# A change to a kernel

A Trainium2 kernel in raw Bass. Each change is traced through the code before it is run; then its result is given, and at the end why.

## The inputs

From the reference program:

~~~python
kernel_name = 'mk_audio_tower_d1_tok_audfeat512_r4_ed8c6d'
~~~

The reference program's inputs, by name, type and shape:

~~~text
x: float32 [64, 375, 128]
L0_tok_W_in: float32 [4, 128, 128]
L0_tok_b_in: float32 [4, 128]
L0_tok_W_out: float32 [4, 128, 128]
L0_tok_b_out: float32 [4, 128]
L0_tok_core_diag: float32 [5, 128]
L0_attn_Q: float32 [8, 128, 128]
L0_attn_V: float32 [8, 128, 16]
L0_ffn_gate_w: float32 [8, 128]
L0_ffn_w1: float32 [8, 512, 128]
L0_ffn_w2: float32 [8, 128, 512]
L0_ffn_w3: float32 [8, 512, 128]
L0_ffn_sw1: float32 [512, 128]
L0_ffn_sw2: float32 [128, 512]
~~~

## The kernel

This version passes the check below. Parts that the changes do not touch are left out, as marked.

~~~python
from contextlib import ExitStack
import concourse.bass as bass
from concourse import mybir
F32 = mybir.dt.float32
BF16 = mybir.dt.bfloat16
I32 = mybir.dt.int32
U32 = mybir.dt.uint32
ALU = mybir.AluOpType
ACT = mybir.ActivationFunctionType
AX = mybir.AxisListType
D = 128
BATCH = 64
FRAMES = 374
TOK = FRAMES // 2
PAIRS = BATCH // 2
HALF = 192
COLS = 2 * HALF
RT = COLS // 128
M1 = TOK - 128
# ... lines 20 to 26 stand in the diff
INNER = 512
# ... lines 28 to 34 stand in the diff
EPS = 1e-5
FIRST_FULL, LAST_FULL = 4, PAIRS - 4
BANKED = 4
LISTED = 8
SHARED_UP = ((PAIRS, 0), (PAIRS, 4), (PAIRS, 6), (PAIRS, 8), (PAIRS, 11), (PAIRS + 1, 2))
SHARED_DOWN = ((PAIRS, 4), (PAIRS, 7), (PAIRS, 9), (PAIRS + 1, 1), (PAIRS + 1, 5))
# ... lines 41 to 47 stand in the diff
def wait_apart(eng, sem, count, met):
    if not isinstance(count, int):
        count = eng.to_reg(count)
        eng.wait_ge(met, 1)
    wait(eng, sem, count)
def iterations(eng, step):
    for it in range(-2, FIRST_FULL):
# ... lines 55 to 59 left out
    for it in range(FIRST_FULL + 2 * turns, PAIRS + 2):
        step(it, it % 2)
def tiles(eng, step, ready=None):
    for t in range(LISTED):
        step(t, t, 0)
    if ready:
        ready()
    with eng.Fori(1, TILES // LISTED - 1) as turn:
        for n in range(LISTED):
            step(turn * LISTED + n, n, turn)
    for t in range((TILES // LISTED - 1) * LISTED, TILES):
        step(t, t % LISTED, t // LISTED)
def has(tile):
    return not isinstance(tile, int) or 0 <= tile < TILES
def runs(pair):
    return not isinstance(pair, int) or 0 <= pair < PAIRS
def tower(nc, xT, w_in, b_in, w_out, b_out, core, q_w, v_w, gate_w, w1, w3, w2, sw1, sw2, out):
    ctx = ExitStack()
    with ctx:
        def sb(name, shape, dt=F32):
            return ctx.enter_context(nc.sbuf_tensor(name, shape, dt))
        def sem(name):
            return ctx.enter_context(nc.semaphore(name))
# ... lines 83 to 95 left out
        sw1_sb = sb("sw1_sb", [128, INNER])
        sw2_sb = sb("sw2_sb", [128, INNER])
        ident = sb("ident", [128, 128])
        before = sb("before", [128, 128], BF16)
# ... lines 100 to 102 left out
        valid_hi = sb("valid_hi", [128, RT])
        valid = sb("valid", [128, RT])
        pad_far = sb("pad_far", [128, RT])
        xin = sb("xin", [128, 2, FRAMES])
        x_sq = sb("x_sq", [128, 2, FRAMES])
        xl = [sb(f"xl{i}", [128, 2, FRAMES]) for i in range(LAYERS)]
        sq = [sb(f"sq{i}", [128, 2, FRAMES]) for i in range(LAYERS)]
        z = [sb(f"z{i}", [128, 2, FRAMES]) for i in range(LAYERS + 1)]
        z_sum = sb("z_sum", [128, 2, FRAMES])
        pooled = sb("pooled", [128, COLS])
# ... lines 113 to 119 left out
        xnT = [sb(f"xnT{i}", [128, COLS]) for i in range(2)]
        QX = HEADS * COLS
# ... lines 122 to 125 left out
        prob = [wide[:, 2 * QX:2 * QX + 3 * COLS].rearrange("p (r n) -> p r n", r=3),
# ... lines 127 to 143 stand in the diff
        top_f = sb("top_f", [128, RT])
        is_top = sb("is_top", [128, RT, E])
        chosen = sb("chosen", [128, RT, E], BF16)
        place = sb("place", [128, RT, E])
# ... lines 148 to 157 stand in the diff
        zero8 = sb("zero8", [1, E])
        list_start = sb("list_start", [1, E])
        count = sb("count", [1, E])
# ... lines 161 to 163 left out
        past_n = sb("past_n", [1, TILES, E])
        t_exp = sb("t_exp", [1, TILES])
# ... lines 166 to 182 stand in the diff
        pT0_ps, pT1_ps, pv_ps, d_ps = bank
        mix_ps, b_ps = side_ps[:, 0:512], side_ps[:, 512:1024]
        up_ps = (pT0_ps, pT1_ps, score_ps[:, 0:512], score_ps[:, 512:1024])
        y_ps = (d_ps, b_ps)
# ... lines 187 to 200 stand in the diff
            return a * 16 + u - (1 if isinstance(a, int) and a < 2 and u > 0 else 0)
        def last_pair(c):
            return isinstance(c, int) and c == PAIRS - 1
        def scores_in(c, n):
            ps = side_ps if last_pair(c) and n % 4 >= 2 else score_ps
            at = 512 * (n % 2)
            return ps[:, at:at + 2 * TOK].rearrange("p (t n) -> p t n", t=2)
        def scores_free(c, n):
# ... lines 209 to 240 stand in the diff
        def _(sp):
            sp.dma_start(w_in_sb[:, :, :], w_in).then_inc(s["mixer_weights"], 16)
            sp.dma_start(xin[:, :, :], xT[:, 0:2 * FRAMES].rearrange("p (a n) -> p a n", a=2)).then_inc(s["xin_loaded"], 16)
# ... lines 244 to 246 left out
            sp.dma_start(w2_sb[:, :], w2).then_inc(s["expert_weights"], 16)
# ... lines 248 to 270 stand in the diff
                if runs(a) and (not isinstance(nxt, int) or nxt < PAIRS):
                    wait(sp, s["mix_mm"], a * 16 + 2)
                    wait(sp, s["x_squared"], a * 2 + 2)
# ... lines 274 to 294 stand in the diff
                    sp.wait_ge(s["z0_act"], PAIRS * 2)
# ... lines 296 to 302 left out
            sp.wait_ge(s["score_mm"], PAIRS * STEPS)
            sp.wait_ge(s["pT_tr"], PAIRS * STEPS)
            for k in range(PAIRS):
                if 2 <= k < PAIRS - XS:
                    load_xs(k + XS)
                if k < 2 * E:
# ... lines 309 to 337 stand in the diff
                    allow_small_or_imprecise_dtypes=True)
            gp.iota(next_place[:, :], pattern=[[CAP, E]], base=0, channel_multiplier=0,
                    allow_small_or_imprecise_dtypes=True)
            gp.iota(list_start[:, :], pattern=[[CAP, E]], base=0, channel_multiplier=0,
                    allow_small_or_imprecise_dtypes=True)
            gp.iota(tile_no[:, :], pattern=[[1, TILES]], base=0, channel_multiplier=0,
                    allow_small_or_imprecise_dtypes=True).then_inc(s["gp_const"], 1)
            gp.wait_ge(s["gp_const"], 5)
            gp.affine_select(out=ident[:, :], in_=ident[:, :], compare_op=ALU.not_equal, fill=1.0,
                             base=0, pattern=[[-1, 128]], channel_multiplier=1).then_inc(s["gp_const"], 1)
            gp.affine_select(out=before[:, :], in_=before[:, :], compare_op=ALU.is_gt, fill=0.0,
# ... lines 349 to 357 stand in the diff
            def step(it, par):
                a, b, d, e = it + 2, it + 1, it - 1, it - 2
                for n in range(STEPS):
# ... lines 361 to 381 left out
                    if runs(a) and n in (5, 8, 9, 11):
                        k = (5, 8, 9, 11).index(n)
                        for h in range(2):
# ... lines 385 to 392 left out
                            left = z[1] if k == 0 else z_sum
                            right = z[0] if k == 2 else z[i + 1]
# ... lines 395 to 441 stand in the diff
            act.dma_start(core_sb[:, :], core).then_inc(s["core_loaded"], 16)
# ... lines 443 to 458 left out
            def step(it, par):
                a, b, c, d = it + 2, it + 1, it, it - 1
                for n in range(STEPS):
# ... lines 462 to 480 left out
                    if n == 6 and runs(b):
                        wait(act, s["xn_tr"], b + 1)
                        act.activation(xnT[1 - par][:, :], b_ps[:, 0:COLS], ACT.Copy).then_inc(s["xnT_ok"], 1)
                    if runs(c):
                        if m == 0:
                            wait(act, s["pT_tr"], (c * 4 + hp - 1) * 3)
# ... lines 487 to 493 stand in the diff
                        mixer_tanh(a, 4 * hp + 1 + m)
# ... lines 495 to 499 left out
                    if n == 10 and runs(b):
                        wait(act, s["h_out"], b + 1)
                        wait(act, s["h2_ok"], (b - 1) * 2)
                        act.activation(h_res[1 - par][:, :, :], h_raw[:, :, :], ACT.Copy).then_inc(s["h_kept"], 1)
            iterations(act, step)
            for k in range(PAIRS):
                if k >= 2:
# ... lines 507 to 515 stand in the diff
                if has(t):
                    w = act.value_load(tab_w[0:1, bass.ds(t, 1)], min_val=0, max_val=(E - 1) * INNER)
                    wait(act, s["up_mm"], (t - SLOTS) * 2 + 2)
                    act.activation(up_w[n % SLOTS][:, 0, :], w1_sb[:, bass.ds(w, INNER)], ACT.Copy)\
                       .then_inc(s["w1_ok"], 1)
# ... lines 521 to 534 left out
            xgT_copy(0, 0)
# ... lines 536 to 542 stand in the diff
        def _(dve):
            dve.memset(ones[:, :], 1.0)
# ... lines 545 to 556 stand in the diff
                for b in range(2):
# ... lines 558 to 560 left out
            for i in range(LAYERS):
# ... lines 562 to 574 stand in the diff
                for t in range(RT):
                    wait_apart(dve, s[stat], n * RT + t + 1, s["gp_const"])
                    dve.bn_aggr(mv[:, t, :], st[:, t, :]).then_inc(s[mean], 1)
            def merge(pair, g, p):
                tr = d_ps[:, 0:COLS].rearrange("p (n v) -> p n v", v=VW)
                wait(dve, s["oT_tr"], pair * 2 + g + 1)
                dve.reciprocal(rden[:, :], tr[:, :, HD]).then_inc(s["rden_ok"], 1)
                wait(dve, s["rden_ok"], pair * 2 + g + 1)
                dve.tensor_tensor(attn[:, :, :], tr[:, :, 0:HD],
                                  rden[:, :].rearrange("p (n o) -> p n o", o=1).to_broadcast([128, RT * 4, HD]),
                                  ALU.mult).then_inc(s["attn_ok"], 1)
# ... lines 586 to 593 stand in the diff
            def pool(b, h):
                wait(dve, s["z_added"], b * 8 + 6 + h + 1)
# ... lines 596 to 602 stand in the diff
                src = b_ps[:, 0:COLS].rearrange("p (b n) -> p b n", b=2)
                dve.tensor_copy(qx[p][:, j // 2, :, HALF * (j % 2):HALF * (j % 2) + HALF], src).then_inc(s["qx_ok"], 1)
            def weighted_copy(g):
                src = pv_ps[:, 0:COLS].rearrange("p (b n) -> p b n", b=2)
# ... lines 607 to 610 left out
            def choose(e):
# ... lines 612 to 618 left out
                dve.tensor_copy(top_f[:, :], top_i[:, :, 0]).then_inc(s["topf_ok"], 1)
                wait(dve, s["topf_ok"], e + 1)
# ... lines 621 to 624 left out
                wait(dve, s["istop_ok"], e + 1)
                dve.tensor_tensor(chosen[:, :, :], is_top[:, :, :],
                                  valid[:, :].rearrange("p (t o) -> p t o", o=1).to_broadcast([128, RT, E]),
                                  ALU.mult).then_inc(s["chosen_ok"], 1)
            def place_rows(e):
                wait(dve, s["rank_mm"], e + 1)
                rank = d_ps[:, 0:RT * E].rearrange("p (t e) -> p t e", t=RT)
                wait(dve, s["next_ok"], e)
                dve.tensor_tensor(place[:, :, :], rank,
                                  next_place[:, :].rearrange("p (o e) -> p o e", o=1).to_broadcast([128, RT, E]),
                                  ALU.add).then_inc(s["place_ok"], 1)
                wait(dve, s["place_ok"], e + 1)
                dve.tensor_tensor(next_place[:, :], next_place[:, :], d_ps[:, RT * E:RT * E + E],
                                  ALU.add).then_inc(s["next_ok"], 1)
                dve.tensor_tensor(place_of[:, :, :], place[:, :, :], chosen[:, :, :], ALU.mult)\
                   .then_inc(s["placeof_ok"], 1)
                wait(dve, s["placeof_ok"], e + 1)
                dve.tensor_reduce(place_f[:, :], place_of[:, :, :], AX.X, ALU.add).then_inc(s["placef_ok"], 1)
                wait(dve, s["placef_ok"], e + 1)
# ... lines 644 to 649 stand in the diff
                dve.tensor_copy(xv[p][:, :, :, 0:HD], heads[:, 0::2, :, :])
                for half in range(2):
                    x = dve.tensor_copy(xv_tail[p][64 * half:64 * half + 64, half, :, 0:HD],
                                        heads[64 * half:64 * half + 64, 1, :, :])
# ... lines 654 to 665 stand in the diff
                    hp, m = divmod(n, 3)
# ... lines 667 to 699 left out
                    if n == 4 and runs(b):
                        wait(dve, s["rstd1_ok"], b + 1)
                        for t in range(RT):
                            dve.tensor_scalar(xn[:, t, :], h_raw[:, t, :], mv1[:, t, 0:1], rstd1[:, t:t + 1],
                                              ALU.subtract, ALU.mult).then_inc(s["xn_ok"], 1)
                    if n == 5 and runs(e):
                        place_rows(e)
                    if n >= 6 and runs(b):
                        qx_copy(b, n - 6 + (n > 9), 1 - par)
                    if n == 7 and runs(d):
# ... lines 710 to 721 stand in the diff
# ... lines 722 to 724 left out
                    if n == 11 and runs(d):
                        wait(dve, s["xn2_tr"], d + 1)
                        wait(dve, s["xn2T_stored"], d * 16)
                        dve.tensor_copy(xn2T[:, :], d_ps[:, 0:COLS]).then_inc(s["xn2T_ok"], 1)
            iterations(dve, step)
            n = 0
            def done(ins):
                nonlocal n
                n += 1
# ... lines 734 to 739 stand in the diff
            done(dve.tensor_copy(ntile[:, :], ntile_i[:, :]))
            done(dve.tensor_tensor_scan(ends[:, :], ntile[:, :], zero8[:, :], 0.0, ALU.add, ALU.add))
            for lo, hi in ((0, LISTED), (LISTED, TILES)):
# ... lines 743 to 750 left out
                done(dve.tensor_reduce(t_exp[:, part], past[:, part, :], AX.X, ALU.add))
# ... lines 752 to 759 stand in the diff
            for k in range(len(ADDED) + 1, PAIRS - 1):
                add_shared(k)
            dve.wait_ge(s["up_weights"], 32 * E)
# ... lines 763 to 766 left out
                    dve.tensor_copy(up_w[n % SLOTS][:, 1, :], w3_sb[:, bass.ds(w, INNER)]).then_inc(s["w3_ok"], 1)
            def hidden(t, n):
# ... lines 769 to 776 left out
                wait(dve, s["down_mm"], t - 1)
                dve.scalar_tensor_tensor(hidT[n % 2][:, :], gate_u[:, :], 0.5, up_ps[2 + n % 2][:, :], ALU.mult, ALU.mult)\
                   .then_inc(s["hid_ok"], 1)
            def step2(t, n, turn):
                up_copy(t + 2, n + 2)
# ... lines 782 to 790 stand in the diff
# ... lines 791 to 794 left out
        def _(pe):
# ... lines 796 to 845 left out
            def scores_of(c, n, p):
# ... lines 847 to 855 left out
                for t in range(2):
                    half = t if m == 1 else m // 2
                    if m == 1:
# ... lines 859 to 865 stand in the diff
                wait(pe, s["pTB_ok"], (q * 4 + hp) * 2 + half - 1)
                probs_T(hp, half, 256 * half)
            def tails_T(q, hp):
                wait(pe, s["exp_ok"], q * STEPS + 3 * hp + 3)
                wait(pe, s["pTA_ok"], q * 4 + hp + 1)
# ... lines 871 to 910 left out
            def shared_up(k):
                if k == 0:
                    pe.wait_ge(s["shared_weights"], 32)
                    pe.wait_ge(s["exp_ok"], PAIRS * STEPS)
                pe.wait_ge(xs_in[k % XS], (k // XS + 1) * 16)
# ... lines 916 to 922 stand in the diff
                    pe.wait_ge(s["pTA_ok"], PAIRS * 4)
                    pe.wait_ge(s["pTB_ok"], PAIRS * 8)
                elif k >= 2:
# ... lines 926 to 937 stand in the diff
                a, b, c, d, e = it + 2, it + 1, it, it - 1, it - 2
                for n in range(STEPS):
                    hp, m = divmod(n, 3)
# ... lines 941 to 985 left out
# ... lines 986 to 992 stand in the diff
                            g = pe.matmul(d_ps[:, t * E:t * E + E], xn2T[:, t * 128:t * 128 + 128],
                                          gate_sb[:, :], start=True, stop=True)
                        g.then_inc(s["gate_mm"], 1)
# ... lines 996 to 1072 left out
    rows = r.results[0]["out_rows"].reshape(BATCH, HALF, D)
    return rows[:, :TOK, :]
~~~

## The check

Each version is built for the chip and then run in the instruction-level simulator with its race detector on. The run must end, and the outputs must be finite and agree with the reference within bounds. A version can fail by a data race, a semaphore race, a deadlock, NaN or inf, wrong values, a read of memory that it has not written, or a refusal by the build. The simulator fills memory that was never written with NaN and refuses most reads of bytes that still belong to an earlier tile.

## Change 1, to the kernel above

~~~diff
--- before.py
+++ after.py
@@ -20,7 +20,6 @@
 LAYERS = 4
 HEADS = 8
 STEPS = 12
-SECOND = 2 * 192 - TOK
 HD = 16
 VW = 32
 E = 8
@@ -28,7 +27,9 @@
 NC = INNER // 128
 TOKENS = BATCH * TOK
 CAP_TILES = -(-TOKENS // 128)
-CAP = CAP_TILES * 128
+REGION = CAP_TILES + 1
+CAP = REGION * 128
+IDW = D + 4
 TILES = (TOKENS + E * 127) // 128
 ROWS = PAIRS * COLS
 NO_ROW = 1 << 20
@@ -41,7 +42,8 @@
 ADDED = ((PAIRS, 5), (PAIRS, 8), (PAIRS + 1, 0), (PAIRS + 1, 3))
 SLOTS = 2
 XS = 4
-FIRST_IDS = PAIRS - 12
+BASES = 4
+FIRST_ROWS = PAIRS - 6
 def wait(eng, sem, count):
     if not (isinstance(count, int) and count <= 0):
         eng.wait_ge(sem, count)
@@ -127,17 +129,19 @@
                 sb("prob1", [128, 3, COLS])]
         w1_sb, w3_sb = wide[:, 0:E * INNER], wide[:, E * INNER:2 * E * INNER]
         pT0 = sb("pT0", [128, HEADS, 2, HALF])
+        pT0_flat = pT0[:, :, :, :].rearrange("p h b n -> p (h b n)")
         pT1 = sb("pT1", [128, HEADS, HALF])
         oT = sb("oT", [128, 2, COLS])
         rden = sb("rden", [128, RT * 4])
         attn = sb("attn", [128, RT * 4, HD])
-        rows = sb("rows", [128, RT, 2 * D])
+        rows = [sb(f"rows{i}", [128, RT, IDW + D]) for i in range(2)]
+        h2 = [r[:, :, IDW:IDW + D] for r in rows]
+        pad_row = sb("pad_row", [128, IDW])
         st2 = sb("st2", [128, RT, 6])
         mv2 = sb("mv2", [128, RT, 2])
         ve2 = sb("ve2", [128, RT])
         rstd2 = sb("rstd2", [128, RT])
-        xn2T_two = sb("xn2T", [128, 2, SECOND])
-        xn2T = xn2T_two[:, :, :].rearrange("p b n -> p (b n)")[:, 0:COLS]
+        xn2T = sb("xn2T", [128, COLS])
         logits = sb("logits", [128, RT, E])
         top = sb("top", [128, RT, 8])
         top_i = sb("top_i", [128, RT, 8], U32)
@@ -148,10 +152,11 @@
         place_of = sb("place_of", [128, RT, E])
         place_f = sb("place_f", [128, RT])
         place_i = sb("place_i", [128, RT], I32)
+        place_all = sb("place_all", [128, PAIRS * RT], I32)
+        row_no = sb("row_no", [128, 1])
+        pad_place = sb("pad_place", [128, E], I32)
         next_place = sb("next_place", [128, E])
         ids_f = sb("ids_f", [128, RT])
-        ids = sb("ids", [128, RT], I32)
-        no_rows = sb("no_rows", [128, (E + 1) * CAP // 128], I32)
         count_i = sb("count_i", [1, E], I32)
         ntile_i = sb("ntile_i", [1, E], I32)
         ntile = sb("ntile", [1, E])
@@ -166,17 +171,21 @@
         t_skip = sb("t_skip", [1, TILES])
         t_row = sb("t_row", [1, TILES])
         t_row2 = sb("t_row2", [1, TILES])
+        t_row3 = sb("t_row3", [1, TILES])
         tab_row = sb("tab_row", [1, TILES], I32)
         tab_w = sb("tab_w", [1, TILES], I32)
-        tile_ids = [sb(f"tile_ids{i}", [128, 1], I32) for i in range(LISTED)]
-        got = [z[i][:, :, :].rearrange("p a n -> p (a n)")[:, 0:2 * D] for i in range(BANKED)]
+        tile_ids = [sb(f"tile_ids{i}", [128, 1], I32) for i in range(2)]
+        z_flat = [z[i][:, :, :].rearrange("p a n -> p (a n)") for i in range(LAYERS + 1)]
+        got = [z_flat[i][:, 0:IDW] for i in range(BANKED)]
+        y_base = [z_flat[i][:, IDW:IDW + D] for i in range(BANKED)]
         xgT = [xn[:, i, :] for i in range(2)]
         res = [h_raw[:, i, :] for i in range(2)]
         half_tanh, gate_u, *hidT = (
             m[:, :, :].rearrange("p a n -> p (a n)")[:, 0:INNER] for m in sq)
-        xs = [m[:, h, :] for m in (xin, x_sq) for h in range(2)]
-        base = [m[:, :, :].rearrange("p a n -> p (a n)")[:, 0:COLS].rearrange("p (t n) -> p t n", t=RT)
-                for m in (z[LAYERS], z_sum)]
+        xs = [m[:, :, :].rearrange("p a n -> p (a n)")[:, 0:COLS] for m in sq]
+        base = [m.rearrange("p (t n) -> p t n", t=RT)
+                for m in (z_flat[LAYERS][:, 0:COLS], z_sum[:, :, :].rearrange("p a n -> p (a n)")[:, 0:COLS],
+                          pooled[:, :], xnT[0][:, :])]
         bank = [ctx.enter_context(nc.psum_tensor(f"bank{i}", [128, 512], F32)) for i in range(4)]
         score_ps = ctx.enter_context(nc.psum_tensor("score_ps", [128, 1024], F32))
         side_ps = ctx.enter_context(nc.psum_tensor("side_ps", [128, 1024], F32))
@@ -187,14 +196,7 @@
         sh_ps = (score_ps[:, 0:512], score_ps[:, 512:1024], mix_ps, b_ps)
         ysh_ps = (pT0_ps, pT1_ps)
         def shared_of(k, c):
-            return xl[2 * (k % 2) + c // 2][:, c % 2, :]
-        def store_base(eng, k):
-            eng.wait_ge(s["base_ok"], k + 1)
-            for t, lo, hi, at in token_pieces():
-                eng.dma_start(row_store[k * COLS + at:k * COLS + at + hi - lo, D:2 * D], base[k % 2][lo:hi, t, :])\
-                   .then_inc(base_out[k % 2], 16)
-        def token_pieces():
-            return ((0, 0, 128, 0), (1, 0, M1, 128), (1, M1, 128, HALF), (2, 0, FRAMES - 256, HALF + 128 - M1))
+            return pT0_flat[:, (4 * (k % 2) + c) * COLS:(4 * (k % 2) + c + 1) * COLS]
         def mix_bank(a, u):
             return pT0_ps if isinstance(a, int) and a < 2 and u % 2 else mix_ps
         def mix_free(a, u):
@@ -209,32 +211,30 @@
             return c * STEPS + n - (3 if last_pair(c) and n >= 4 else 1)
         def probs_T_bank(n):
             return pT0_ps if n % 2 == 0 else pT1_ps
-        lists = nc.dram_tensor("lists", ((E + 1) * CAP, 1), I32, kind="Internal").ap()
-        row_store = nc.dram_tensor("row_store", (ROWS, 2 * D), F32, kind="Internal").ap()
-        xn2_store = nc.dram_tensor("xn2_store", (ROWS, D), F32, kind="Internal").ap()
-        xn2T_store = nc.dram_tensor("xn2T_store", (PAIRS * 128, FRAMES), F32, kind="Internal").ap()
+        sorted_rows = nc.dram_tensor("sorted_rows", (E * CAP + 128, IDW), F32, kind="Internal").ap()
+        sorted_y = nc.dram_tensor("sorted_y", (E * CAP + 128, D), F32, kind="Internal").ap()
+        h2_store = nc.dram_tensor("h2_store", (PAIRS * COLS, D), F32, kind="Internal").ap()
+        xn2T_store = nc.dram_tensor("xn2T_store", (PAIRS * 128, COLS), F32, kind="Internal").ap()
         s = {n: sem(n) for n in (
             "mixer_weights", "biases", "core_loaded", "attn_weights", "expert_weights", "shared_weights",
-            "filled", "lists_cleared",
+            "filled", "dummy_rows", "dummy_y",
             "gp_const", "dve_const", "core_ready",
             "xin_loaded", "x_squared", "mix_mm", "mix_act", "z0_act", "squared", "z_added", "pooled_ok",
             "hT_tr", "h_out", "stat1", "mean1", "var1_eps", "rstd1_ok", "xn_ok", "xn_tr", "xnT_ok",
             "qx_mm", "qx_ok", "xv_mm", "xv_ok", "h_kept",
             "score_mm", "max_ok", "exp_ok", "pT_tr", "pTA_ok", "pTB_ok", "pv_mm", "oT_ok", "oT_tr",
             "rden_ok", "attn_ok", "h2_ok", "stat2", "mean2", "var2_eps", "rstd2_ok", "xn2_ok",
-            "rows_stored", "xn2_tr", "xn2T_ok", "gate_mm", "logits_ok", "top_ok", "topi_ok", "topf_ok",
+            "xn2_tr", "xn2T_ok", "gate_mm", "logits_ok", "top_ok", "topi_ok", "topf_ok",
             "istop_ok", "chosen_ok", "rank_mm", "place_ok", "placeof_ok", "placef_ok", "placei_ok",
-            "next_ok", "ids_stepped", "ids_ok", "scattered",
+            "next_ok", "ids_stepped", "ids_ok", "scattered", "place_kept", "pad_ok", "padded", "y_scattered",
             "table_step", "table_ok",
-            "xn2_stored", "xn2T_stored", "up_weights", "sh_mm", "gelu_ok", "ysh_mm", "base_ok", "w1_ok", "w3_ok",
+            "h2_stored", "xn2T_stored", "up_weights", "sh_mm", "gelu_ok", "ysh_mm", "base_ok", "w1_ok", "w3_ok",
             "up_mm", "x_tr", "xgT_ok", "tanh_ok", "gate_ok", "hid_ok",
-            "down_mm", "res_ok")}
-        ids_in = [sem(f"ids_in{i}") for i in range(LISTED)]
+            "tile_ids_ok", "down_mm", "res_ok")}
         xs_in = [sem(f"xs_in{i}") for i in range(XS)]
-        base_in = [sem(f"base_in{i}") for i in range(2)]
-        base_out = [sem(f"base_out{i}") for i in range(2)]
+        base_in = [sem(f"base_in{i}") for i in range(BASES)]
         got_in = [sem(f"got_in{i}") for i in range(BANKED)]
-        base_got = [sem(f"base_got{i}") for i in range(BANKED)]
+        y_in = [sem(f"y_in{i}") for i in range(BANKED)]
         stored = [sem(f"stored{i}") for i in range(2)]
         block = ctx.enter_context(nc.Block())
         @block.sync
@@ -248,23 +248,25 @@
             sp.dma_start(sw1_sb[:, :], sw1).then_inc(s["shared_weights"], 16)
             sp.dma_start(sw2_sb[:, :], sw2).then_inc(s["shared_weights"], 16)
             sp.wait_ge(s["filled"], 1)
-            sp.dma_start(lists.rearrange("(p n) a -> p (n a)", p=128), no_rows[:, :]).then_inc(s["lists_cleared"], 16)
+            sp.dma_start(sorted_rows[E * CAP:E * CAP + 128, :], pad_row[:, :]).then_inc(s["dummy_rows"], 16)
+            sp.dma_start(sorted_y[E * CAP:E * CAP + 128, :], pad_row[:, 0:D]).then_inc(s["dummy_y"], 16)
             def load_xs(k):
                 if k >= XS:
                     sp.wait_ge(s["sh_mm"], (k - XS) * NC + NC)
                 sp.wait_ge(s["xn2T_stored"], (k + 1) * 16)
                 sp.dma_start(xs[k % XS], xn2T_store[k * 128:k * 128 + 128, :]).then_inc(xs_in[k % XS], 16)
-            def load_ids(t, n, turn):
-                wait(sp, stored[n % 2], ((turn - 1) * (LISTED // 2) + n // 2 + 1) * 16)
-                place_t = sp.value_load(tab_row[0:1, bass.ds(t, 1)], min_val=0, max_val=(E + 1) * CAP_TILES - 1)
-                sp.dma_start(tile_ids[n][:, :], lists[bass.ds(place_t * 128, 128), :]).then_inc(ids_in[n], 16)
             def load_base(k):
-                if k >= 2:
-                    sp.wait_ge(base_out[k % 2], k // 2 * 64)
-                sp.wait_ge(s["rows_stored"], (k + 1) * 80)
-                for t, lo, hi, at in token_pieces():
-                    sp.dma_start(base[k % 2][lo:hi, t, :], row_store[k * COLS + at:k * COLS + at + hi - lo, D:2 * D])\
-                      .then_inc(base_in[k % 2], 16)
+                if k >= BASES:
+                    sp.wait_ge(s["y_scattered"], (k - BASES + 1) * RT * 16)
+                sp.wait_ge(s["h2_stored"], (k + 1) * 16)
+                sp.dma_start(base[k % BASES], h2_store[k * COLS:(k + 1) * COLS, :].rearrange("(t p) x -> p t x", t=RT))\
+                  .then_inc(base_in[k % BASES], 16)
+            def load_rows(t, n):
+                place_t = sp.value_load(tab_row[0:1, bass.ds(t, 1)], min_val=0, max_val=E * REGION)
+                sp.dma_start(got[n % BANKED], sorted_rows[bass.ds(place_t * 128, 128), :]).then_inc(got_in[n % BANKED], 16)
+                return place_t
+            def load_y(place_t, n):
+                sp.dma_start(y_base[n % BANKED], sorted_y[bass.ds(place_t * 128, 128), :]).then_inc(y_in[n % BANKED], 16)
             def step(it, par):
                 a, d = it + 2, it - 1
                 nxt = a + 1
@@ -274,21 +276,18 @@
                     src = xT[:, bass.ds(nxt * (2 * FRAMES), 2 * FRAMES)]
                     sp.dma_start(xin[:, :, :], src.rearrange("p (a n) -> p a n", a=2)).then_inc(s["xin_loaded"], 16)
                 if isinstance(it, int) and it == PAIRS:
+                    sp.wait_ge(s["hT_tr"], PAIRS)
+                    sp.wait_ge(s["xv_mm"], PAIRS)
+                    sp.wait_ge(s["score_mm"], PAIRS * STEPS)
                     for k in range(2):
+                        load_base(k + 2)
                         load_xs(k + XS)
                 if runs(d):
-                    wait(sp, s["xn2_ok"], d * RT + RT)
-                    for t, lo, hi, at in ((0, 0, 128, 0), (1, 0, 64, 128), (1, 64, SECOND - 128, HALF + TOK),
-                                          (1, SECOND - 128, 128, HALF), (2, 0, 128, 256 - SECOND + HALF)):
-                        sp.dma_start(row_store[bass.ds(d * COLS + at, hi - lo), :], rows[lo:hi, t, :])\
-                          .then_inc(s["rows_stored"], 16)
-                        sp.dma_start(xn2_store[bass.ds(d * COLS + at, hi - lo), :], rows[lo:hi, t, 0:D])\
-                          .then_inc(s["xn2_stored"], 16)
-                    if isinstance(it, int) and it == PAIRS:
-                        load_base(2)
+                    wait(sp, s["h2_ok"], d * 2 + 2)
+                    sp.dma_start(h2_store[bass.ds(d * COLS, COLS), :].rearrange("(t p) x -> p t x", t=RT), h2[1 - par])\
+                      .then_inc(s["h2_stored"], 16)
                     wait(sp, s["xn2T_ok"], d + 1)
-                    sp.dma_start(xn2T_store[bass.ds(d * 128, 128), :].rearrange("p (b n) -> p b n", b=2),
-                                 xn2T_two[:, :, 0:TOK]).then_inc(s["xn2T_stored"], 16)
+                    sp.dma_start(xn2T_store[bass.ds(d * 128, 128), :], xn2T[:, :]).then_inc(s["xn2T_stored"], 16)
                 if isinstance(it, int) and it == PAIRS - 2:
                     sp.wait_ge(s["mix_mm"], PAIRS * 16)
                     sp.wait_ge(s["x_squared"], PAIRS * 2)
@@ -309,29 +308,35 @@
                     w_sb, w_up = (w1_sb, w1) if k % 2 == 0 else (w3_sb, w3)
                     part = slice(k // 2 * INNER, k // 2 * INNER + INNER)
                     sp.dma_start(w_sb[:, part], w_up[:, part]).then_inc(s["up_weights"], 16)
-                if 2 <= k < PAIRS - 1:
-                    load_base(k + 1)
-                if k == FIRST_IDS:
+                if 2 <= k < PAIRS - 2:
+                    load_base(k + 2)
+                if k == FIRST_ROWS:
+                    sp.wait_ge(s["dummy_rows"], 16)
+                    sp.wait_ge(s["dummy_y"], 16)
                     sp.wait_ge(s["scattered"], 16 * PAIRS * RT)
+                    sp.wait_ge(s["padded"], 16 * E)
                     sp.wait_ge(s["table_ok"], 4)
-                if FIRST_IDS <= k < FIRST_IDS + LISTED:
-                    load_ids(k - FIRST_IDS, k - FIRST_IDS, 0)
-            store_base(sp, PAIRS - 1)
-            def more_ids(t, n, turn):
-                if has(t + LISTED):
-                    load_ids(t + LISTED, n, turn + 1)
-            tiles(sp, more_ids)
+                    first = [load_rows(t, t) for t in range(BANKED)]
+            sp.wait_ge(s["y_scattered"], 16 * PAIRS * RT)
+            for t in range(BANKED):
+                load_y(first[t], t)
+            def more_rows(t, n, turn):
+                if has(t + BANKED):
+                    wait(sp, s["tile_ids_ok"], t + 1)
+                    load_y(load_rows(t + BANKED, n), n)
+            tiles(sp, more_rows)
             for par in range(2):
                 sp.wait_ge(stored[par], 16 * ((TILES + 1 - par) // 2))
         @block.gpsimd
         def _(gp):
-            gp.memset(no_rows[:, :], NO_ROW).then_inc(s["filled"], 1)
+            gp.memset(pad_row[:, 0:D], 0.0)
+            gp.memset(pad_row[:, D:IDW], float(NO_ROW)).then_inc(s["filled"], 1)
             gp.memset(ident[:, :], 0.0).then_inc(s["gp_const"], 1)
             gp.memset(before[:, :], 1.0).then_inc(s["gp_const"], 1)
-            gp.memset(valid[:, 0:2], 1.0)
-            gp.memset(valid[:, 2:3], 0.0).then_inc(s["gp_const"], 1)
-            gp.memset(valid_hi[:, 0:2], 0.0)
-            gp.memset(valid_hi[:, 2:3], 1.0).then_inc(s["gp_const"], 1)
+            gp.memset(valid[:, :], 1.0).then_inc(s["gp_const"], 1)
+            gp.memset(valid_hi[:, :], 0.0).then_inc(s["gp_const"], 1)
+            gp.iota(row_no[:, :], pattern=[[0, 1]], base=0, channel_multiplier=1,
+                    allow_small_or_imprecise_dtypes=True)
             gp.iota(ids_f[:, :], pattern=[[128, RT]], base=0, channel_multiplier=1,
                     allow_small_or_imprecise_dtypes=True)
             gp.iota(expert_no[:, :], pattern=[[1, E]], base=0, channel_multiplier=0,
@@ -349,9 +354,11 @@
                              base=0, pattern=[[1, 128]], channel_multiplier=-1).then_inc(s["gp_const"], 1)
             gp.affine_select(out=valid[:, 1:2], in_=valid[:, 1:2], compare_op=ALU.is_ge, fill=0.0,
                              base=M1 - 1, pattern=[[0, 1]], channel_multiplier=-1)
+            gp.affine_select(out=valid[:, 2:3], in_=valid[:, 2:3], compare_op=ALU.is_ge, fill=0.0,
+                             base=HALF + TOK - 257, pattern=[[0, 1]], channel_multiplier=-1)
             gp.affine_select(out=valid_hi[:, 1:2], in_=valid_hi[:, 1:2], compare_op=ALU.is_gt, fill=1.0,
-                             base=SECOND - 128, pattern=[[0, 1]], channel_multiplier=-1).then_inc(s["gp_const"], 1)
-            gp.wait_ge(s["dve_const"], 4)
+                             base=HALF - 128, pattern=[[0, 1]], channel_multiplier=-1).then_inc(s["gp_const"], 1)
+            gp.wait_ge(s["dve_const"], 3)
             def square(a, i, h):
                 wait(gp, s["mix_act"], a * 16 + 4 * i + h + 1)
                 gp.tensor_tensor(sq[i][:, h, :], xl[i][:, h, :], xl[i][:, h, :], ALU.mult).then_inc(s["squared"], 1)
@@ -395,47 +402,41 @@
                             gp.tensor_tensor(z_sum[:, h, :], left[:, h, :], right[:, h, :], ALU.add)\
                               .then_inc(s["z_added"], 1)
                     if n == 7 and runs(e):
-                        wait_apart(gp, s["scattered"], e * RT * 16, s["filled"])
+                        wait_apart(gp, s["scattered"], (e - 1) * RT * 16, s["filled"])
                         wait_apart(gp, s["ids_stepped"], e, s["filled"])
-                        gp.tensor_copy(ids[:, :], ids_f[:, :]).then_inc(s["ids_ok"], 1)
+                        gp.tensor_copy(rows[par][:, :, D], ids_f[:, :]).then_inc(s["ids_ok"], 1)
                         wait_apart(gp, s["ids_ok"], e + 1, s["filled"])
                         gp.tensor_scalar(ids_f[:, :], ids_f[:, :], float(COLS), None, ALU.add).then_inc(s["ids_stepped"], 1)
+                        wait_apart(gp, s["xn2_ok"], e * RT + RT, s["filled"])
                         wait_apart(gp, s["placei_ok"], e + 1, s["filled"])
-                        if isinstance(e, int) and e == 0:
-                            gp.wait_ge(s["lists_cleared"], 16)
                         for t in range(RT):
-                            gp.indirect_dma_start(lists, bass.IndirectOffsetOnAxis(ap=place_i[:, t:t + 1], axis=0),
-                                                  ids[:, t:t + 1], None, bounds_check=E * CAP - 1,
+                            gp.indirect_dma_start(sorted_rows,
+                                                  bass.IndirectOffsetOnAxis(ap=place_i[:, t:t + 1], axis=0),
+                                                  rows[par][:, t, 0:IDW], None, bounds_check=E * CAP - 1,
                                                   oob_is_err=False).then_inc(s["scattered"], 16)
             iterations(gp, step)
-            gp.wait_ge(s["rows_stored"], 80 * PAIRS)
-            def gather(t, n, turn):
-                if not has(t):
-                    return
-                wait_apart(gp, ids_in[n % LISTED], (turn + 1 + n // LISTED) * 16, s["filled"])
-                wait_apart(gp, s["res_ok"], t - BANKED + 1, s["filled"])
-                gp.indirect_dma_start(got[n % BANKED][:, :], None, row_store,
-                                      bass.IndirectOffsetOnAxis(ap=tile_ids[n % LISTED][:, :], axis=0),
-                                      bounds_check=ROWS - 1, oob_is_err=False).then_inc(got_in[n % BANKED], 16)
+            gp.wait_ge(s["pad_ok"], 1)
+            for e in range(E):
+                gp.indirect_dma_start(sorted_rows, bass.IndirectOffsetOnAxis(ap=pad_place[:, e:e + 1], axis=0),
+                                      pad_row[:, :], None, bounds_check=E * CAP - 1,
+                                      oob_is_err=False).then_inc(s["padded"], 16)
+            gp.wait_ge(s["place_kept"], PAIRS)
+            for k in range(PAIRS):
+                gp.wait_ge(s["base_ok"], k + 1)
+                for t in range(RT):
+                    gp.indirect_dma_start(sorted_y,
+                                          bass.IndirectOffsetOnAxis(ap=place_all[:, k * RT + t:k * RT + t + 1], axis=0),
+                                          base[k % BASES][:, t, :], None, bounds_check=E * CAP - 1,
+                                          oob_is_err=False).then_inc(s["y_scattered"], 16)
             def scatter(t, n, turn):
-                gather(t + BANKED, n + BANKED, turn)
+                wait_apart(gp, got_in[n % BANKED], (turn * (LISTED // BANKED) + n // BANKED + 1) * 16, s["filled"])
+                wait_apart(gp, stored[n % 2], (turn * (LISTED // 2) + n // 2) * 16, s["filled"])
                 wait_apart(gp, s["res_ok"], t + 1, s["filled"])
-                gp.indirect_dma_start(out, bass.IndirectOffsetOnAxis(ap=tile_ids[n][:, :], axis=0),
+                gp.tensor_copy(tile_ids[n % 2][:, :], got[n % BANKED][:, D:D + 1]).then_inc(s["tile_ids_ok"], 1)
+                wait_apart(gp, s["tile_ids_ok"], t + 1, s["filled"])
+                gp.indirect_dma_start(out, bass.IndirectOffsetOnAxis(ap=tile_ids[n % 2][:, :], axis=0),
                                       res[n % 2][:, :], None, bounds_check=ROWS - 1,
                                       oob_is_err=False).then_inc(stored[n % 2], 16)
-            def gather_first(t, src, cols, ready):
-                gp.indirect_dma_start(got[t][:, cols], None, src,
-                                      bass.IndirectOffsetOnAxis(ap=tile_ids[t][:, :], axis=0),
-                                      bounds_check=ROWS - 1, oob_is_err=False).then_inc(ready, 16)
-            gp.wait_ge(s["xn2_stored"], 80 * PAIRS)
-            for t in range(BANKED):
-                gp.wait_ge(ids_in[t], 16)
-                gather_first(t, xn2_store, slice(0, D), got_in[t])
-            for par in range(2):
-                gp.wait_ge(base_out[par], PAIRS // 2 * 64)
-            for t in range(BANKED):
-                gp.wait_ge(s["x_tr"], t + 1)
-                gather_first(t, row_store, slice(0, 2 * D), base_got[t])
             tiles(gp, scatter)
         @block.scalar
         def _(act):
@@ -487,7 +488,7 @@
                         wait(act, s["max_ok"], c * STEPS + n + 1)
                         for t in range(2):
                             row, half = (2, t) if m == 1 else (t, m // 2)
-                            e = act.activation(prob[hp % 2][:, row, half * SECOND:half * SECOND + TOK],
+                            e = act.activation(prob[hp % 2][:, row, half * HALF:half * HALF + TOK],
                                                scores_in(c, n)[:, t, :], ACT.Exp, bias=neg_max[:, n % 4, t:t + 1])
                         e.then_inc(s["exp_ok"], 1)
                     if runs(a) and m != 2:
@@ -507,9 +508,7 @@
                     act.wait_ge(s["ysh_mm"], k - 1)
                 for c in range(NC):
                     act.wait_ge(s["sh_mm"], k * NC + c + 1)
-                    act.activation(shared_of(k, c), sh_ps[c][:, 0:FRAMES], ACT.Gelu).then_inc(s["gelu_ok"], 1)
-                if 1 <= k < PAIRS - 1:
-                    store_base(act, k - 1)
+                    act.activation(shared_of(k, c), sh_ps[c][:, 0:COLS], ACT.Gelu).then_inc(s["gelu_ok"], 1)
             act.wait_ge(s["up_weights"], 32 * E)
             act.wait_ge(s["table_ok"], 4)
             def up_copy(t, n):
@@ -536,7 +535,6 @@
             up_copy(0, 0)
             xgT_copy(1, 1)
             up_copy(1, 1)
-            store_base(act, PAIRS - 2)
             activate(0, 0)
             tiles(act, step2)
         @block.vector
@@ -545,12 +543,15 @@
             dve.memset(minus_half[:, :], -0.5)
             dve.memset(zero8[:, :], 0.0)
             dve.memset(pooled[:, :], 0.0)
+            for r in rows:
+                dve.memset(r[:, :, D:IDW], 0.0)
             for p in range(2):
                 dve.memset(xv[p][:, :, :, 0:HD], 0.0)
                 dve.memset(xv[p][:, :, :, HD:HD + 1], 1.0)
                 dve.memset(xv[p][:, :, :, HD + 1:VW], 0.0)
                 dve.memset(xv_tail[p][:, :, :, :], 0.0)
-                dve.memset(prob[p][:, :, TOK:SECOND], 0.0)
+                dve.memset(prob[p][:, :, TOK:HALF], 0.0)
+                dve.memset(prob[p][:, :, HALF + TOK:COLS], 0.0)
             dve.memset(rden[:, :], 0.0).then_inc(s["dve_const"], 1)
             dve.wait_ge(s["dve_const"], 1)
             for p in range(2):
@@ -562,13 +563,11 @@
                 w = dve.tensor_scalar(w_out_c[:, i, :], w_out_sb[:, i, :], core_abs[:, i + 1:i + 2], None, ALU.mult)
             w.then_inc(s["core_ready"], 1)
             dve.wait_ge(s["gp_const"], 8)
-            dve.scalar_tensor_tensor(ids_f[:, :], valid_hi[:, :], float(HALF - SECOND), ids_f[:, :], ALU.mult, ALU.add)\
-               .then_inc(s["dve_const"], 1)
             dve.tensor_tensor(valid[:, :], valid[:, :], valid_hi[:, :], ALU.add).then_inc(s["dve_const"], 1)
-            dve.wait_ge(s["dve_const"], 3)
+            dve.wait_ge(s["dve_const"], 2)
             dve.tensor_scalar(pad_far[:, :], valid[:, :], -float(NO_ROW), float(NO_ROW), ALU.mult, ALU.add)\
                .then_inc(s["dve_const"], 1)
-            dve.wait_ge(s["dve_const"], 4)
+            dve.wait_ge(s["dve_const"], 3)
             def layernorm(src, st, mv, stat, mean, n):
                 for t in range(RT):
                     dve.bn_stats(st[:, t, :], src[t]).then_inc(s[stat], 1)
@@ -586,8 +585,8 @@
                 wait(dve, s["attn_ok"], pair * 2 + g + 1)
                 wait(dve, s["h_kept"], pair + 1)
                 if g == 0:
-                    wait(dve, s["rows_stored"], pair * 80)
-                dve.tensor_tensor(rows[:, :, D + 64 * g:D + 64 * g + 64],
+                    wait(dve, s["h2_stored"], (pair - 1) * 16)
+                dve.tensor_tensor(h2[p][:, :, 64 * g:64 * g + 64],
                                   h_res[p][:, :, 64 * g:64 * g + 64],
                                   attn[:, :, :].rearrange("p (t h) v -> p t (h v)", t=RT),
                                   ALU.add).then_inc(s["h2_ok"], 1)
@@ -596,7 +595,7 @@
                 if h == 0:
                     wait(dve, s["hT_tr"], b)
                 pairs = z_sum[:, h, :].rearrange("p (n two) -> p n two", two=2)
-                dve.tensor_tensor(pooled[:, h * SECOND:h * SECOND + TOK], pairs[:, :, 0], pairs[:, :, 1],
+                dve.tensor_tensor(pooled[:, h * HALF:h * HALF + TOK], pairs[:, :, 0], pairs[:, :, 1],
                                   ALU.add).then_inc(s["pooled_ok"], 1)
             def qx_copy(b, j, p):
                 wait(dve, s["qx_mm"], b * 8 + j + 1)
@@ -644,6 +643,8 @@
                 wait(dve, s["scattered"], e * RT * 16)
                 dve.tensor_tensor(place_i[:, :], place_f[:, :], pad_far[:, :], ALU.add)\
                    .then_inc(s["placei_ok"], 1)
+                dve.tensor_tensor(place_all[:, bass.ds(e * RT, RT)], place_f[:, :], pad_far[:, :], ALU.add)\
+                   .then_inc(s["place_kept"], 1)
             def values_copy(c, p):
                 wait(dve, s["xv_mm"], c + 1)
                 heads = b_ps[:, 0:384].rearrange("p (c h v) -> p c h v", c=3, h=HEADS)
@@ -654,12 +655,10 @@
                 x.then_inc(s["xv_ok"], 1)
             def add_shared(k):
                 y = ysh_ps[k % 2]
-                dve.wait_ge(base_in[k % 2], (k // 2 + 1) * 64)
+                dve.wait_ge(base_in[k % BASES], (k // BASES + 1) * 16)
                 dve.wait_ge(s["ysh_mm"], k + 1)
-                dve.tensor_tensor(base[k % 2][:, 0:2, :], base[k % 2][:, 0:2, :],
-                                  y[:, 0:256].rearrange("p (t n) -> p t n", t=2), ALU.add)
-                dve.tensor_tensor(base[k % 2][0:FRAMES - 256, 2, :], base[k % 2][0:FRAMES - 256, 2, :],
-                                  y[0:FRAMES - 256, 256:384], ALU.add).then_inc(s["base_ok"], 1)
+                dve.tensor_tensor(base[k % BASES], base[k % BASES],
+                                  y[:, 0:COLS].rearrange("p (t n) -> p t n", t=RT), ALU.add).then_inc(s["base_ok"], 1)
             def step(it, par):
                 b, c, d, e = it + 1, it, it - 1, it - 2
                 for n in range(STEPS):
@@ -710,12 +709,12 @@
                         merge(d, 1, 1 - par)
                     if n == 7 and runs(d):
                         wait(dve, s["h2_ok"], d * 2 + 2)
-                        layernorm([rows[:, t, D:2 * D] for t in range(RT)], st2, mv2, "stat2", "mean2", d)
+                        layernorm([h2[1 - par][:, t, :] for t in range(RT)], st2, mv2, "stat2", "mean2", d)
                     if n == 9 and runs(d):
                         wait(dve, s["rstd2_ok"], d + 1)
-                        wait(dve, s["xn2_stored"], d * 80)
+                        wait(dve, s["scattered"], (d - 1) * RT * 16)
                         for t in range(RT):
-                            dve.tensor_scalar(rows[:, t, 0:D], rows[:, t, D:2 * D], mv2[:, t, 0:1],
+                            dve.tensor_scalar(rows[1 - par][:, t, 0:D], h2[1 - par][:, t, :], mv2[:, t, 0:1],
                                               rstd2[:, t:t + 1], ALU.subtract, ALU.mult).then_inc(s["xn2_ok"], 1)
                     if n == 9 and runs(b):
                         qx_copy(b, 4, 1 - par)
@@ -734,6 +733,8 @@
                 ins.then_inc(s["table_step"], 1)
                 dve.wait_ge(s["table_step"], n)
             dve.wait_ge(s["next_ok"], PAIRS)
+            dve.tensor_tensor(pad_place[:, :], next_place[:, :], row_no[:, :].to_broadcast([128, E]), ALU.add)\
+               .then_inc(s["pad_ok"], 1)
             done(dve.tensor_tensor(count[:, :], next_place[0:1, :], list_start[:, :], ALU.subtract))
             done(dve.tensor_scalar(count_i[:, :], count[:, :], 127.0, None, ALU.add))
             done(dve.tensor_scalar(ntile_i[:, :], count_i[:, :], 7, None, ALU.arith_shift_right))
@@ -752,8 +753,9 @@
                 done(dve.tensor_tensor(past_n[:, part, :], past[:, part, :], over_tiles(ntile[:, :]), ALU.mult))
                 done(dve.tensor_reduce(t_skip[:, part], past_n[:, part, :], AX.X, ALU.add))
                 done(dve.tensor_tensor(t_row[:, part], tile_no[:, part], t_skip[:, part], ALU.subtract))
-                done(dve.tensor_scalar(t_row2[:, part], t_exp[:, part], float(CAP_TILES), None, ALU.mult))
-                dve.tensor_tensor(tab_row[:, part], t_row2[:, part], t_row[:, part], ALU.add)\
+                done(dve.tensor_scalar(t_row2[:, part], t_exp[:, part], float(REGION), None, ALU.mult))
+                done(dve.tensor_tensor(t_row3[:, part], t_row2[:, part], t_row[:, part], ALU.add))
+                dve.tensor_scalar(tab_row[:, part], t_row3[:, part], float(E * REGION), None, ALU.min)\
                    .then_inc(s["table_ok"], 1)
                 dve.tensor_scalar(tab_w[:, part], t_exp[:, part], float(E - 1), float(INNER), ALU.min, ALU.mult)\
                    .then_inc(s["table_ok"], 1)
@@ -782,9 +784,8 @@
                 hidden(t + 1, n + 1)
                 wait(dve, stored[n % 2], (turn * (LISTED // 2) + n // 2) * 16)
                 wait(dve, s["down_mm"], t + 1)
-                if isinstance(t, int) and t < BANKED:
-                    dve.wait_ge(base_got[t], 16)
-                dve.tensor_tensor(res[n % 2][:, :], got[n % BANKED][:, D:2 * D], y_ps[n % 2][:, 0:D], ALU.add)\
+                wait(dve, y_in[n % BANKED], (turn * (LISTED // BANKED) + n // BANKED + 1) * 16)
+                dve.tensor_tensor(res[n % 2][:, :], y_base[n % BANKED], y_ps[n % 2][:, 0:D], ALU.add)\
                    .then_inc(s["res_ok"], 1)
             up_copy(0, 0)
             up_copy(1, 1)
@@ -859,7 +860,7 @@
                         q = qx[p][:, hp, half, 128:256]
                     else:
                         q = qx[p][:, hp, half, 256 * t:256 * t + 128]
-                    v = pe.matmul(out[:, t, :], q, xnT[p][:, half * SECOND:half * SECOND + TOK], start=True, stop=True)
+                    v = pe.matmul(out[:, t, :], q, xnT[p][:, half * HALF:half * HALF + TOK], start=True, stop=True)
                 v.then_inc(s["score_mm"], 1)
             def main_T(q, hp, half):
                 wait(pe, s["exp_ok"], q * STEPS + 3 * hp + 2 + half)
@@ -916,7 +917,7 @@
                 for c in range(NC):
                     if k > 0:
                         pe.wait_ge(s["gelu_ok"], (k - 1) * NC + c + 1)
-                    pe.matmul(sh_ps[c][:, 0:FRAMES], sw1_sb[:, c * 128:c * 128 + 128], xs[k % XS],
+                    pe.matmul(sh_ps[c][:, 0:COLS], sw1_sb[:, c * 128:c * 128 + 128], xs[k % XS],
                               start=True, stop=True).then_inc(s["sh_mm"], 1)
             def shared_down(k):
                 if k == 0:
@@ -926,12 +927,11 @@
                     pe.wait_ge(s["base_ok"], k - 1)
                 y = ysh_ps[k % 2]
                 for t in range(RT):
-                    count = min(128, FRAMES - 128 * t)
                     for c in range(NC):
                         if t == 0:
                             pe.wait_ge(s["gelu_ok"], k * NC + c + 1)
-                        m = pe.matmul(y[0:count, t * 128:t * 128 + 128],
-                                      shared_of(k, c)[:, t * 128:t * 128 + count],
+                        m = pe.matmul(y[:, t * 128:t * 128 + 128],
+                                      shared_of(k, c)[:, t * 128:t * 128 + 128],
                                       sw2_sb[:, c * 128:c * 128 + 128], start=(c == 0), stop=(c == NC - 1))
                 m.then_inc(s["ysh_mm"], 1)
             def step(it, par):
@@ -986,7 +986,7 @@
                     if n == 10 and runs(d):
                         wait(pe, s["xn2_ok"], d * RT + RT)
                         three_transposes(lambda t: d_ps[:, t * 128:t * 128 + 128],
-                                         lambda t: rows[:, t, 0:D], s["xn2_tr"])
+                                         lambda t: rows[1 - par][:, t, 0:D], s["xn2_tr"])
                     if n == 0 and runs(e):
                         wait(pe, s["xn2T_ok"], e + 1)
                         for t in range(RT):
~~~

### Trace

1. The diff, in order.
- Constants: `SECOND` goes. `REGION` = 95, `CAP` = 95*128 = 12160, `IDW` = 132, `BASES` = 4, `FIRST_ROWS` = 26.
- SBUF: `rows` becomes two buffers [128,3,260] with `h2` as their tail. `pad_row`, `place_all`, `row_no`, `pad_place`, `t_row3` and `y_base` are new. `xs` moves to `sq`, `shared_of` to `pT0`, and `base` to four buffers.
- DRAM: `sorted_rows`, `sorted_y` and `h2_store` replace `lists`, `row_store` and `xn2_store`.
- Semaphores: `h2_stored`, `y_scattered`, `padded`, `pad_ok`, `place_kept`, `tile_ids_ok`, `y_in`, `dummy_rows` and `dummy_y` are new. `base_out`, `ids_in` and `base_got` go.
- SP: stores h2, loads bases, and loads sorted rows and y directly.
- Pool: masks, ids in a row column, row scatter, pad scatter, y scatter, output scatter.
- ACT, DVE, PE: strides of `HALF`, 384 columns for the shared expert, a `min` in the tile table.

2. Masks. `valid[:,1]` keeps p <= 58, tokens 128..186. `valid_hi[:,1]` becomes 1 where 64-p > 0 fails, so p >= 64, column 192 on. `valid[:,2]` keeps p <= 122, column 378 = 192+186. These are the 374 real columns. `gp_const` still gets four memsets, one iota and three selects = 8, and `dve_const` gets 1, 2, 3. This agrees with `dve.wait_ge(s["dve_const"], 3)`.

3. Stride changes. `pooled` is zeroed in full, and `pool` writes 0..186 and 192..378. `prob` has both gaps zeroed, `TOK:HALF` and `HALF+TOK:COLS`. All 384 columns of `xn2T` are written by `dve.tensor_copy(xn2T[:, :], ...)`. Matmul outputs of 384 fp32 fit one bank.

4. Row places. `next_place` starts at e*12160. With count <= 11968, a pad scatter from `next_place + row_no` reaches at most offset 12095, inside the region. All values are below 2^24. Padding columns get place 2^20 and fail `bounds_check=E * CAP - 1`. Spare tiles get `min` 760, which is row 97280 = E*CAP, the dummy block. `pad_row` carries 2^20 in column D, so pad rows are skipped at `out`.

5. Can the row scatter mix counts on `scattered`? At pair e Pool waits (e-1)*48 after issuing pair e-1. For e=2 that is 48 with pair 1's three scatters possibly in flight. Those scatters waited for `placei_ok` >= 2, and DVE wrote it after `wait(dve, s["scattered"], e * RT * 16)` with e=1, i.e. 48. The count was already complete before the later increments were issued. DVE's (d-1)*48 at n=9 follows the same wait at n=5. This closes.

6. Does the same hold for `h2_stored`? SP issues `sp.dma_start(h2_store[...], h2[1 - par]).then_inc(s["h2_stored"], 16)` after `h2_ok` >= 2d+2 and never waits for the preceding store. DVE reuses the buffer after `wait(dve, s["h2_stored"], (pair - 1) * 16)`.
- Pair 0: no wait, writes h2[0]; SP issues store 0.
- Pair 1: threshold 0, writes h2[1]; SP issues store 1.
- Pair 2: threshold 16, rewrites h2[0].

Store 0 must be complete, yet store 1 may be in flight with it. Sixteen increments can be made up of both stores. Does another wait force store 0 before store 1 is issued? The printed SP waits between them are on `mix_mm`, `x_squared`, `h2_ok` and `xn2T_ok`. The `xn2T_stored` semaphore belongs to another DMA. The Trainium skill's DMA page says two DMAs in flight on one semaphore can fill each other's count, and that completion is not FIFO per issuing engine. The old wait was `pair * 80`, everything issued. The new one is not. A middle trip, pair 16, waits for 240 while stores 14 and 15 may both be open. The question stays open and is a finding.

7. `y_scattered`. Pool issues three scatters for each k after only `gp.wait_ge(s["base_ok"], k + 1)`. SP waits (k-3)*48 before overwriting `base[k % 4]`. For k=4 the threshold is 48, for pair 0's scatters. Pairs 1, 2 and 3 may already be issued, since their bases were loaded without any `y_scattered` wait. Increments of pair 1 can meet the threshold while a scatter of pair 0 still reads `base[0]`. This is the same fault. It recurs to k=31, threshold 1344.

8. `load_base` also waits `h2_stored` >= (k+1)*16. By then many stores are issued, and step 6 leaves those counts without a completed prefix.

9. Who writes `sorted_y` before `load_y`? The dummy block is written by SP, and real places by `base` scatters through `place_all`, whose padding entries are out of bounds. Pad scatters go only to `sorted_rows`. An expert with 1500 rows uses 12 tiles = 1536 rows, so rows 1500..1535 of its region in `sorted_y` are never written. `load_y` reads all 128 rows of the tile. With NaN in unwritten memory, `load_y` reads NaN on those partitions. The output scatter drops them because the id is 2^20, but NaN has been read on the way. Only counts that are all multiples of 128 would avoid it. This second finding comes in the tile phase, far after step 6.

10. Tile phase order. `got[n % 4]` is reloaded after `tile_ids_ok` >= t+1, which follows `res_ok` >= t+1. `y_base` is read by that same `res` add, so its reload is ordered. `tile_ids[n % 2]` is rewritten after `stored[n % 2]` reaches all prior stores of that parity; t=2 waits 16. This closes.

11. Are the first `load_rows` ordered with the scatters? They wait `scattered` 16*96 and `padded` 16*8, all that is issued. `load_y` waits the full `y_scattered` 16*96. The dummy writes touch rows from E*CAP on, outside the scatter bound, so the actual bytes are disjoint.

12. Weighing. The count on `h2_stored` is ambiguous from pair 2, and `y_scattered` repeats the pattern from k=4. The unwritten pad rows of `sorted_y` are a near certain fault on data but are reached only in the expert tiles. The earliest fault is the wait at pair 2 that either store's increments can meet, so a semaphore race is expected first. If queue order were credited for these DMAs, NaN on the way would follow.

Verdict before the run: it fails with a semaphore race (chance of passing: 10 in 100).

### Result

The version failed with a semaphore race.

~~~text
SemaphoreRace: SP (I-246) waits for semaphore $172 y_scattered >= 48, which can be met by Pool (I-2017) (incremented it to 16), Pool (I-2020) (incremented it to 32), Pool (I-2023) (incremented it to 48) and also by Pool (I-2047) (incremented it to 160), Pool (I-2050) (incremented it to 176), Pool (I-2053) (incremented it to 192): on hardware the wait may pass after either.
~~~

## Trying a fix

Step 7 found this: SP's 48 counts pair 0's scatters (I-2017, I-2020, I-2023), yet pair 3's (I-2047, I-2050, I-2053) can supply increments. Making Pool finish earlier pairs before issuing another orders every count. Step 6's `h2_stored` wait gets the same cure: everything issued, `pair * 16`.

~~~diff
--- before.py
+++ after.py
@@ -424,4 +424,5 @@
             for k in range(PAIRS):
                 gp.wait_ge(s["base_ok"], k + 1)
+                wait(gp, s["y_scattered"], k * RT * 16)
                 for t in range(RT):
                     gp.indirect_dma_start(sorted_y,
@@ -586,5 +587,5 @@
                 wait(dve, s["h_kept"], pair + 1)
                 if g == 0:
-                    wait(dve, s["h2_stored"], (pair - 1) * 16)
+                    wait(dve, s["h2_stored"], pair * 16)
                 dve.tensor_tensor(h2[p][:, :, 64 * g:64 * g + 64],
                                   h_res[p][:, :, 64 * g:64 * g + 64],
~~~

Pair k's scatters now follow completion of `k * RT * 16`, so no later increment can fill SP's count. Store n likewise follows all earlier h2 stores, which also orders the counts in `load_base`. Both waits name only DMAs already issued, so no deadlock is expected. The main risk is the fault of step 9: tail rows of `sorted_y` remain unwritten and are read by `load_y`, which the check may refuse. Chance of passing: 52 in 100.

The patched version produced NaN or inf.

~~~text
NonfiniteError: sorted_y has 3328 nan elements, 20.3125%
~~~

### A second try, on top of the first

The run shows the first cause was right: the semaphore race is gone, and the fault of step 9, which it hid, now shows. 3328 elements at D = 128 are 26 rows, and 20.3125% of the 128 * 128 elements that one `load_y` reads. Its tile holds 102 written rows and 26 never written. `base` scatters reach only real places in `sorted_y`, because `pad_far` sends padding out of bounds; `dummy_y` fills only the block at `E * CAP`. The change pads `sorted_rows` through `pad_place` but leaves the same tails of `sorted_y` unwritten. A repair can write these rows before SP loads them. A second scatter of zeros through `pad_place` writes just those places, and SP's wait on `padded` must then count both sets, 32 * E.

~~~diff
--- before.py
+++ after.py
@@ -315,5 +315,5 @@
                     sp.wait_ge(s["dummy_y"], 16)
                     sp.wait_ge(s["scattered"], 16 * PAIRS * RT)
-                    sp.wait_ge(s["padded"], 16 * E)
+                    sp.wait_ge(s["padded"], 32 * E)
                     sp.wait_ge(s["table_ok"], 4)
                     first = [load_rows(t, t) for t in range(BANKED)]
@@ -420,4 +420,7 @@
                 gp.indirect_dma_start(sorted_rows, bass.IndirectOffsetOnAxis(ap=pad_place[:, e:e + 1], axis=0),
                                       pad_row[:, :], None, bounds_check=E * CAP - 1,
+                                      oob_is_err=False).then_inc(s["padded"], 16)
+                gp.indirect_dma_start(sorted_y, bass.IndirectOffsetOnAxis(ap=pad_place[:, e:e + 1], axis=0),
+                                      pad_row[:, 0:D], None, bounds_check=E * CAP - 1,
                                       oob_is_err=False).then_inc(s["padded"], 16)
             gp.wait_ge(s["place_kept"], PAIRS)
~~~

Each expert's last tile ends at most 127 rows past its count, and the pad scatter covers 128 rows from that count, so every loaded row is written. The greatest offset, 12095, stays inside the region, so real rows of the next expert are untouched. SP waits 256, all sixteen scatters, before any `load_y`, so the count is unambiguous. The remaining risk is a later fault in the tile phase, for instance around `tile_ids` or `y_in`. Chance of passing: 80 in 100.

The patched version passed the check.

The run confirms that both reported faults are gone; the patched version was not run on a chip. It adds more order than needed: Pool drains each pair's scatters before the next, and DVE waits for the other `h2` buffer's store, giving up both overlaps. The `h2_stored` wait was never tested alone. "writes just those places" is false: each pad scatter writes 128 rows, of which the tile lacked 26. "Both waits name only DMAs already issued" holds for Pool alone: DVE can reach `pair * 16` before SP has issued the store of `pair - 1`. No deadlock follows, because that store needs no DVE work that comes after the wait.

## Why change 1 failed

The Trainium skill's DMA page says that DMAs in flight on one semaphore can fill each other's count. Before the change `base_out[k % 2]` kept one count per base slot.

Unwritten memory is NaN to the simulator, whether or not the result is later dropped. The old gather skipped pad ids by `bounds_check`; the new load reads whole tiles.

By the page a chip could be harmed too: a load could overwrite a base still being read. Not run.

The trace in hindsight. The forecast of a semaphore race was right, but step 12 put the wrong wait first: "the earliest fault is the wait at pair 2". The reported wait is the one that step 7 traced correctly, at k = 4.

No run reported `h2_stored`, and the first try tightened it, so its fault is not proven. Step 6 set the `xn2T_stored` semaphore aside as belonging to another DMA. The skill's DMA page says a semaphore increment lands only after every earlier write from that engine, across its queues. SP issues h2 store 0 before xn2T store 0, and DVE waits for the latter's full count at n = 11 of pair 1, before pair 2 rewrites `h2[0]`. That likely closes the reuse that step 6 feared. The same order bears on step 8: SP waits for `xn2T_ok` >= 32 before the end of its last trip, and DVE signals that only after 31 full `xn2T_stored` counts, so h2 stores 0 to 30 have likely landed before the later base loads.

Step 9's second fault was one for the check: it appeared once the race was gone, and the patched version passed after zeros were scattered into `sorted_y`. The `res` add keeps each row apart and the output scatter drops the padding rows by their id, so these zeros do not change `out`; they only give the check written memory to read.

To carry over. When one semaphore counts DMAs that free several buffers in rotation, check how many of those DMAs can be in flight when a partial count is awaited; a wait for less than everything that may have been issued by then needs one semaphore per slot, an order that puts each later increment after the counted ones or after the wait, or an earlier wait that already shows the counted ones landed. When whole tiles are loaded, check that every padding row that a loaded tile covers was written.
